# A change to a kernel

A Trainium2 kernel in raw Bass. Each change is traced through the code before it is run; then its result is given, and at the end why.

## The inputs

From the reference program:

~~~python
kernel_name = 'mk_flamingo_gated_d2_seqx_r4_a01b9a'
~~~

The reference program's inputs, by name, type and shape:

~~~text
x: float32 [4, 512, 256]
ctx_1024: float32 [4, 512, 256]
mask_BxS2_bf1: bool [4, 512]
mask_Bx1xSxS2_if1: int32 [4, 1, 512, 512]
g_xattn: float32 [2]
g_ffn: float32 [2]
L0_xattn_Wq: float32 [256, 256]
L0_xattn_bq: float32 [256]
L0_xattn_Wk: float32 [256, 256]
L0_xattn_bk: float32 [256]
L0_xattn_Wv: float32 [256, 256]
L0_xattn_bv: float32 [256]
L0_xattn_Wp: float32 [256, 256]
L0_xattn_bp: float32 [256]
L0_ffn_w1: float32 [1024, 256]
L0_ffn_b1: float32 [1024]
L0_ffn_w2: float32 [256, 1024]
L0_ffn_b2: float32 [256]
L1_xattn_W_q: float32 [256, 256]
L1_xattn_b_q: float32 [256]
L1_xattn_W_k: float32 [256, 256]
L1_xattn_b_k: float32 [256]
L1_xattn_W_v: float32 [256, 256]
L1_xattn_b_v: float32 [256]
L1_xattn_W_o: float32 [256, 256]
L1_xattn_b_o: float32 [256]
L1_ffn_w_router: float32 [8, 256]
L1_ffn_w1_stack: float32 [8, 256, 256]
L1_ffn_w2_stack: float32 [8, 256, 256]
L1_ffn_ws1: float32 [512, 256]
L1_ffn_ws2: float32 [256, 512]
~~~

## The kernel

This version passes the check below. Parts that the changes do not touch are left out, as marked.

~~~python
from contextlib import ExitStack
import numpy as np
import concourse.bass as bass
from concourse import mybir
F32 = mybir.dt.float32
BF16 = mybir.dt.bfloat16
I32 = mybir.dt.int32
U32 = mybir.dt.uint32
U16 = mybir.dt.uint16
U8 = mybir.dt.uint8
ALU = mybir.AluOpType
ACT = mybir.ActivationFunctionType
AX = mybir.AxisListType
P = 128
B, S, D = 4, 512, 256
HEADS, HD = 16, 16
NT = S // P
KT = D // P
HID = 1024
HT = HID // P
EXPERTS, EF, SF = 8, 256, 512
UNITS = EXPERTS + 1
EPS = 1e-5
# ... lines 24 to 39 stand in the diff
def unit_start(e):
# ... lines 41 to 77 stand in the diff
    with ctx:
        def sb(name, shape, dt=F32):
            return ctx.enter_context(nc.sbuf_tensor(name, shape, dt))
        def sem(name):
            return ctx.enter_context(nc.semaphore(name))
        x = sb("x_tok", [P, B * NT, D])
        big = sb("operands", [P, 2 * 2 * HEADS * S], BF16)
        q_op = big[:, 0:2 * HEADS * S].rearrange("p (s h n) -> p s h n", s=2, h=HEADS)
        k_op = big[:, 2 * HEADS * S:].rearrange("p (s h n) -> p s h n", s=2, h=HEADS)
        probs = sb("probs", [P, 2, 4, S])
        parts = sb("parts", [P, ITEMS, 3, S], BF16)
        ctx_k = sb("ctx_k", [P, KT, S])
        ctx_v = sb("ctx_v", [P, KT, S])
        xn = sb("xn", [P, NT, D])
        xnT = sb("xnT", [P, KT, S])
# ... lines 93 to 99 stand in the diff
        o_feat = sb("o_feat", [P, KT, S])
        w_att = sb("w_att", [P, 4, KT, D])
        bqk = sb("bqk", [P, 2, ITEMS])
        bv_bc = sb("bv_bc", [P, D])
# ... lines 104 to 107 left out
        ident = sb("ident", [P, P])
# ... lines 109 to 114 left out
        tok_gate = sb("tok_gate", [P, B * NT])
        mrow8 = sb("mrow8", [1, S], U8)
        mask_row = sb("mask_row", [1, S], BF16)
        stats = sb("stats", [P, NT, 6])
# ... lines 119 to 126 stand in the diff
        rot_tmp = m_stage[:, 0, :].bitcast(F32)
        m_on = sb("m_on", [P, NT, S], BF16)
        m_add_q = sb("m_add_q", [P, 2, NT, S], BF16)
        m_add_k = sb("m_add_k", [P, 3, NT, S], BF16)
        row_any = sb("row_any", [P, 2, NT])
        any_bc, any_big = tables[:, 0, :], tables[:, 1, :]
        junk = v_tmp[:, 0, :].bitcast(BF16)
        ps = ctx.enter_context(nc.psum_tensor("ps", [P, 8, S], F32))
        ST_BANK, MAX_BANK, PV_BANK, A_BANK, B_BANK = (0, 1, 2), (3, 4), 5, 6, 7
        x_in = [sem(f"x_in{n}") for n in range(B)]
        const_in = sem("const_in")
        w_in = sem("w_in")
        const_ok = sem("const_ok")
        gate_ok = sem("gate_ok")
        chain = sem("dve_chain")
        ln_done = sem("ln_done")
        a_filled, a_drained = sem("a_filled"), sem("a_drained")
        b_filled, b_drained = sem("b_filled"), sem("b_drained")
        ctxk_in, ctxv_in = sem("ctxk_in"), sem("ctxv_in")
# ... lines 146 to 152 stand in the diff
        max_filled, max_drained = sem("max_filled"), sem("max_drained")
        st_filled, exp_done = sem("st_filled"), sem("exp_done")
        pv_done, heads_out = sem("pv_done"), sem("heads_out")
        v_ready = sem("v_ready")
        m_split = sem("m_split")
        key_ok = sem("key_ok")
        x_upd = sem("x_upd")
        mstage_in = sem("mstage_in")
        m_stage_free = sem("m_stage_free")
        rows_in = sem("rows_in")
        out_done = sem("out_done")
        m_ready = sem("m_ready")
# ... lines 165 to 176 stand in the diff
            "ln", "t_filled", "t_drained", "u_filled", "u_drained", "h_ready", "d_filled", "d_drained",
            "w_in", "w_ok", "r_filled", "g_diff", "g_exp", "gate", "x_done")) for l in range(2)]
        FROM_ONE = {"pe": ("t_filled", "d_filled"), "act": ("t_drained", "u_drained"), "dve": ("d_drained", "gate")}
        def count_from_one(eng, who):
            for l in range(2):
                for k in FROM_ONE[who]:
                    eng.sem_inc(ff[l][k], 1)
        alpha_ok = sem("alpha_ok")
        w2_sums = sem("w2_sums")
        stood = sem("stood")
        chain0, chain1 = sem("dve_chain_ff0"), sem("dve_chain_ff1")
        U_BANK, D_BANK, T_BANK, R_BANK = (0, 1, 2, 3), (4, 5), 6, 7
# ... lines 189 to 195 left out
        w2_abs = fview[:, 12288:12288 + HT * D].rearrange("p (k n) -> p k n", k=HT)
# ... lines 197 to 206 left out
        top = sb("top", [P, NT, 8])
        top_i = sb("top_i", [P, NT, 8], U32)
        top_f = sb("top_f", [P, NT, 2])
        g_w = sb("g_w", [P, NT, 4])
# ... lines 211 to 217 stand in the diff
            def load(dst, src, s):
                sp.dma_start(dst, src).then_inc(s, 16)
            def load_weights(l):
                if l:
                    sp.wait_ge(b_drained, B_END[0])
                    sp.wait_ge(x_upd, 2 * B)
# ... lines 224 to 226 left out
                load(bv_bc[:, :], d[f"l{l}_bv"].partition_broadcast(P), w_in)
                load(bo_bc[:, :], d[f"l{l}_bo"].partition_broadcast(P), w_in)
            def load_ctx(dst, n, s):
                load(dst[:, :, :], d["ctxT"][n].rearrange("(k p) n -> p k n", p=P), s)
# ... lines 231 to 285 stand in the diff
                    sp.wait_ge(maskrow, g)
                load(mrow8[:, :], d["mask_row"][n:n + 1, :], mrow_in)
            load(x[:, 0:NT, :], d["x"][0].rearrange("(t p) n -> p t n", p=P), x_in[0])
            load(ident[:, :], d["ident"], const_in)
# ... lines 290 to 296 left out
            load_weights(0)
            ctx_k_load(0, 0)
            for n in range(1, B):
                load(x[:, n * NT:(n + 1) * NT, :], d["x"][n].rearrange("(t p) n -> p t n", p=P), x_in[n])
# ... lines 301 to 337 stand in the diff
                    load(w1_s, d["w1T"].rearrange("(k p) n -> p k n", p=P), w)
                    load(w1_n, d["w1"].rearrange("(k p) n -> p k n", p=P), w)
                    load(w2_s, d["w2T"].rearrange("(k p) n -> p k n", p=P), w)
                    load(b1_col[:, :], d["b1"], w)
# ... lines 342 to 348 left out
            with sp.Fori(0, B) as n:
                sp.wait_ge(ff[1]["d_drained"], 1 + n * 2 * UNITS + 2 * UNITS)
                sp.dma_start(out[bass.ds(n, 1), :, :].rearrange("a (t p) n -> p (a t) n", p=P),
                             x[:, bass.ds(n * NT, NT), :]).then_inc(out_done, 16)
# ... lines 353 to 359 stand in the diff
            pool.tensor_copy(ident_b[:, :], ident[:, :]).then_inc(const_ok, 1)
            def attention(l):
                for _, kind, n, k in plans[l]:
# ... lines 363 to 369 stand in the diff
                            pool.wait_ge(split_done, item)
                        pool.tensor_tensor(rest[:, :], src, parts[:, k, 0, :], ALU.subtract).then_inc(rest_done, 1)
                    if kind == "D":
                        pool.wait_ge(mid_done, item + 1)
                        pool.wait_ge(rest_done, item + 1)
                        pool.tensor_tensor(parts[:, k, 2, :], rest[:, :], parts[:, k, 1, :],
                                           ALU.subtract).then_inc(split_done, 1)
# ... lines 377 to 379 left out
            with pool.Fori(0, B) as n:
                for e in range(UNITS):
                    for t in range(unit_tiles(e)):
# ... lines 383 to 385 left out
                        pool.tensor_tensor(h, h, h, ALU.mult).then_inc(s["h_ready"], 1)
        @block.scalar
        def _(act):
# ... lines 389 to 391 left out
            def attention(l):
                for e in plans[l]:
# ... lines 394 to 404 left out
                    if kind == "STEP":
                        G = STEPS * g + k
# ... lines 407 to 473 left out
        def _(pe):
            def bank_a(e):
                if a_order[e] > 1:
                    pe.wait_ge(a_drained, a_order[e] - 1)
                return ps[:, A_BANK, :]
            def bank_b(e):
# ... lines 480 to 498 stand in the diff
                mm = pe.matmul(ps[:, ST_BANK[o % 3], :], k_op[0:ST_K, sl, h, kt * P:(kt + 1) * P],
                               q_op[0:ST_K, sl, h, :], start=True, stop=(l == 0))
                if l:
                    mm = pe.matmul(ps[:, ST_BANK[o % 3], :], ident_b[:, :], m_add_k[:, g % 3, kt, :],
                                   start=False, stop=True)
                mm.then_inc(st_filled, 1)
            def value_product(g, s):
                G, kt = STEPS * g + s, s % 4
                if s == 0:
                    pe.wait_ge(v_ready, g + 1)
                pe.wait_ge(exp_done, 4 * G + 4)
# ... lines 510 to 516 stand in the diff
                for e in plans[l]:
                    _, kind, n, k = e
                    g = batch(l, n)
                    if kind == "T":
                        bank = bank_a(e)
                        pe.wait_ge(ln_done, g + 1)
# ... lines 523 to 529 stand in the diff
                            mm = pe.matmul(bank, ones_b[:, :], m_on[:, t, :], start=(t == 0), stop=(t == NT - 1))
                        mm.then_inc(b_filled, 1)
                    if kind == "J":
# ... lines 533 to 542 stand in the diff
                        mm.then_inc(a_filled, 1)
                    if kind == "R":
                        bank = bank_b(e)
                        pe.wait_ge(a_drained, a_order[(l, "J", n, k)])
# ... lines 547 to 557 stand in the diff
                        for t in range(2):
                            tok = (2 * k + t) * P
                            for c in range(KT):
                                mm = pe.matmul(bank[:, t * D:(t + 1) * D], ctx_v[:, c, tok:tok + P],
# ... lines 562 to 582 stand in the diff
                        bank = bank_b(e)
                        pe.wait_ge(heads_out, 4 * g + k + 1)
                        for t in range(NT):
                            mm = pe.transpose(bank[:, t * P:(t + 1) * P], o_heads[:, k % 2, t * P:(t + 1) * P],
                                              ident[:, :])
                        mm.then_inc(b_filled, 1)
                    if kind == "OF":
                        bank = bank_a(e)
                        pe.wait_ge(b_drained, b_order[(l, "OT", n, 3)])
                        for t in range(NT):
                            mm = pe.transpose(bank[:, t * P:(t + 1) * P], o_tok[:, t, k * P:(k + 1) * P], ident[:, :])
                        mm.then_inc(a_filled, 1)
                    if kind == "OP":
                        bank = bank_b(e)
                        pe.wait_ge(a_drained, a_order[(l, "OF", n, 1)])
# ... lines 598 to 616 left out
            def up0(n):
                s = ff[0]
                pe.wait_ge(s["t_drained"], 1 + n * KT + KT)
                for t in range(HT):
                    pe.wait_ge(s["u_drained"], 1 + n * HT + max(0, t - 3))
                    for c in range(KT):
                        mm = pe.matmul(ps[:, U_BANK[t % 4], :], w1_s[:, c, t * P:(t + 1) * P], xnT[:, c, :],
                                       start=(c == 0), stop=(c == KT - 1))
                    mm.then_inc(s["u_filled"], 1)
            def down0(n):
                s = ff[0]
                pe.wait_ge(s["u_drained"], 1 + n * HT + HT)
                for half in range(2):
                    pe.wait_ge(s["d_drained"], 1 + n * 2)
                    for t in range(2):
                        tok = (2 * half + t) * P
                        for c in range(HT):
                            mm = pe.matmul(ps[:, D_BANK[half], t * D:(t + 1) * D], hid[:, c, tok:tok + P],
                                           w2_s[:, c, :], start=(c == 0), stop=(c == HT - 1))
# ... lines 636 to 648 stand in the diff
            pe.wait_ge(alpha_ok, 2)
            with pe.Fori(0, B - 1) as n:
                up0(n)
                tokens(s, n + 1)
# ... lines 653 to 655 left out
            pe.wait_ge(s["u_drained"], 1 + HT * B)
            pe.wait_ge(s["d_drained"], 1 + 2 * B)
            pe.wait_ge(s["t_drained"], 1 + KT * B)
# ... lines 659 to 661 left out
            def route(n):
                pe.wait_ge(s["t_drained"], 1 + n * KT + KT)
# ... lines 664 to 704 left out
        def _(dve):
            links = [0]
            def link(ins):
                links[0] += 1
                ins.then_inc(chain, 1)
                dve.wait_ge(chain, links[0])
# ... lines 711 to 734 left out
            def attention(l):
                for e in plans[l]:
                    _, kind, n, k = e
                    g = batch(l, n)
                    item = ITEMS * g + k
                    if kind == "LN":
                        if l == 0:
                            dve.wait_ge(x_in[n], 16)
                        else:
                            dve.wait_ge(ff[0]["x_done"], 2 * n + 2)
                        if n:
                            dve.wait_ge(a_filled, a_order[(l, "T", n - 1, 1)])
                        elif l:
# ... lines 748 to 754 stand in the diff
                            dve.wait_ge(rest_done, item)
                        dve.tensor_tensor(rot_tmp, ps[:, B_BANK, :], sin_t, ALU.mult).then_inc(b_drained, 1)
                        link(dve.tensor_tensor(rotated[:, :], f[:, k, :], cos_t, ALU.mult))
# ... lines 758 to 808 stand in the diff
                            dve.wait_ge(v_ready, g + 1)
                        else:
                            link(last)
                    if kind == "OT":
                        dve.wait_ge(b_filled, b_order[e])
                        if g and k == 0:
                            pl, pn = divmod(g - 1, B)
                            dve.wait_ge(a_filled, a_order[(pl, "OF", pn, 1)])
                        heads = ps[:, B_BANK, :].rearrange("p (t j c) -> p t j c", t=NT, j=4)
                        link(dve.reciprocal(rec[:, :, :].unsqueeze(3), heads[:, :, :, HD:HD + 1]))
                        dve.tensor_tensor(o_tok[:, :, 64 * k:64 * k + 64].rearrange("p t (j c) -> p t j c", j=4),
                                          heads[:, :, :, 0:HD], rec[:, :, :].unsqueeze(3).to_broadcast([P, NT, 4, HD]),
                                          ALU.mult).then_inc(b_drained, 1)
                    if kind == "OP":
                        dve.wait_ge(b_filled, b_order[e])
                        dve.tensor_tensor(upd[:, :, :], ps[:, B_BANK, :].rearrange("p (t n) -> p t n", t=2),
                                          bo_bc[:, :].unsqueeze(1).to_broadcast([P, 2, D]), ALU.add).then_inc(b_drained, 1)
                        dve.wait_ge(b_drained, b_order[e])
                        for t in range(2):
                            r = n * NT + 2 * k + t
                            gt = tok_gate[:, r:r + 1] if l == 0 else tanhg[:, 1:2]
                            last = dve.scalar_tensor_tensor(x[:, r, :], upd[:, t, :], gt, x[:, r, :], ALU.mult, ALU.add)
                        last.then_inc(x_upd, 1)
                        dve.wait_ge(x_upd, 2 * g + k + 1)
# ... lines 833 to 871 stand in the diff
                    dve.tensor_reduce(to, bank, AX.X, ALU.max).then_inc(max_drained, 1)
                else:
                    dve.wait_ge(max_drained, o)
                    dve.tensor_tensor_reduce(junk, bank, m_add_q[:, (g - B) % 2, qt, :], 1.0, LOWEST,
# ... lines 876 to 882 stand in the diff
            attention(0)
            def ff_norm(s, l, n, count):
                dve.wait_ge(x_upd, n * 2 + 2 + 2 * B * l)
                dve.wait_ge(s["t_filled"], 1 + n * KT)
                layer_norm(x[:, bass.ds(n * NT, NT), :], count).then_inc(s["ln"], 1)
            s = ff[0]
            dve.wait_ge(a_filled, A_END[0])
# ... lines 890 to 892 left out
            dve.tensor_scalar(alpha1[:, :], alpha1[:, :], 1.0 / D, None, ALU.mult).then_inc(alpha_ok, 1)
            dve.wait_ge(w2_sums, 1)
            dve.tensor_scalar(alpha2[:, :], ps[:, D_BANK[0], 0:D], 1.0 / HID, None, ALU.mult).then_inc(alpha_ok, 1)
# ... lines 896 to 975 left out
    rot = np.zeros((P, P), np.float32)
# ... lines 977 to 986 left out
def kernel(x, ctx_1024, mask_BxS2_bf1, mask_Bx1xSxS2_if1, g_xattn, g_ffn,
# ... lines 988 to 993 left out
    A = np.asarray
    key_mask = A(mask_BxS2_bf1).view(np.uint8)
    pair_mask = A(mask_Bx1xSxS2_if1)[:, 0]
    arrays = {
        "x": A(x), "ctxT": A(ctx_1024).transpose(0, 2, 1), "g_xattn": A(g_xattn), "g_ffn": A(g_ffn),
# ... lines 999 to 1008 stand in the diff
        "we2T": A(L1_ffn_w2_stack).transpose(0, 2, 1), "ws1T": A(L1_ffn_ws1).T, "ws2T": A(L1_ffn_ws2).T,
        **tables_of_shape(),
    }
# ... lines 1012 to 1019 left out
~~~

## The check

Each version is built for the chip and then run in the instruction-level simulator with its race detector on. The run must end, and the outputs must be finite and agree with the reference within bounds. A version can fail by a data race, a semaphore race, a deadlock, NaN or inf, wrong values, a read of memory that it has not written, or a refusal by the build. The simulator fills memory that was never written with NaN and refuses most reads of bytes that still belong to an earlier tile.

## Change 1, to the kernel above

~~~diff
--- before.py
+++ after.py
@@ -24,16 +24,17 @@
 BIG = 1e30
 LOWEST = -3e38
 SCALE = HD ** -0.5
-VW = 32
+VW = HD + 1
 PARTS = 6 * HD
 MAX_K = PARTS + 1
 ST_K = MAX_K + 3
 Q_PART = [0, 1, 2, 0, 1, 0]
 K_PART = [0, 0, 0, 1, 1, 2]
 ITEMS = 4
-READS = 2 * (3 + 6) + 1
+FILLS = (6 + 6 + 1, 6 + 6)
 CONSTS = 8
 LN_LINKS, GATE_LINKS = 21, 20
+LAG = 6
 STEPS = 16
 def unit_tiles(e):
     return (SF if e == 0 else EF) // P
@@ -41,37 +42,51 @@
     return sum(unit_tiles(j) for j in range(e))
 TILES = unit_start(UNITS)
 def plan_layer(masked):
-    def prep_at(n, s):
-        rot = not masked
-        table = {
-            0: [("LN", 0)], 2: [("T", 0), ("T", 1)] + ([("C", 0)] if masked else []),
-            3: [("J", 0)], 4: [("J", 1)] + ([("R", 0)] if rot else []),
-            5: [("H", 0)], 6: [("J", 2), ("D", 0)] + ([("R", 1)] if rot else []),
-            7: [("H", 1)], 8: [("J", 3), ("D", 1)] + ([("R", 2)] if rot else []),
-            9: [("H", 2)], 10: [("D", 2)] + ([("R", 3)] if rot else []),
-            11: [("H", 3)], 13: [("D", 3)],
-        }
-        return [(kind, n, k) for kind, k in table.get(s, [])] if n < B else []
-    plan = []
-    for s in range(STEPS):
-        plan += prep_at(0, s)
-    for s in range(STEPS):
-        plan += [("MAX", 0, s)] + prep_at(1, s)
-    plan.append(("M", 0, 0))
-    for n in range(B):
-        plan += [("V", n, 0), ("V", n, 1)]
-        for s in range(STEPS):
-            plan.append(("STEP", n, s))
-            if s and s % 4 == 0:
-                plan.append(("E", n, s // 4 - 1))
-            if s > 4 and s % 4 == 1:
-                plan.append(("OT", n, s // 4 - 1))
-            plan += prep_at(n + 2, s)
-        plan.append(("PV", n, STEPS - 1))
-        plan.append(("E", n, 3))
-        if n + 1 < B:
-            plan.append(("M", n + 1, 0))
-        plan += [("OT", n, 3), ("OF", n, 0), ("OF", n, 1), ("OP", n, 0), ("OP", n, 1)]
+    rot = not masked
+    prep = {2: [("LN", 0)], 3: [("T", 0), ("T", 1)], 4: [("J", 0)], 5: [("J", 1)], 6: [("H", 0)],
+            7: [("D", 0), ("H", 1)], 8: [("D", 1)], 9: [("J", 2)], 10: [("J", 3)],
+            11: [("H", 2)], 12: [("D", 2), ("H", 3)], 13: [("D", 3)]}
+    if rot:
+        for at, k in ((5, 0), (6, 1), (10, 2), (11, 3)):
+            prep[at] = [("R", k)] + prep[at] if at in (6, 11) else prep[at] + [("R", k)]
+        prep[6] = [("H", 0), ("R", 1)]
+        prep[11] = [("H", 2), ("R", 3)]
+    else:
+        for at, k in ((8, 0), (10, 1), (11, 2), (12, 3)):
+            prep[at] = prep.get(at, []) + [("C", k)]
+        prep[12] = [("C", 3)]
+        prep[13] = [("C", 4), ("H", 2)]
+        prep[14] = [("D", 2), ("H", 3)]
+        prep[15] = [("D", 3)]
+        prep[11] = [("C", 2)]
+    plan = [(kind, 0, k) for v in sorted(prep) for kind, k in prep[v]]
+    plan += [("F", 0, 0), ("F", 0, 1), ("V", 0, 0), ("V", 0, 1)]
+    for q in range(-LAG, B * STEPS + 5):
+        if q < 0:
+            plan.append(("MAX", 0, q + LAG))
+        elif q < B * STEPS:
+            plan.append(("STEP", q // STEPS, q % STEPS))
+        if q == B * STEPS:
+            plan.append(("PV", B - 1, STEPS - 1))
+        done = q + LAG - 1
+        if 0 <= done < B * STEPS and done % 4 == 3:
+            plan.append(("M", done // STEPS, done % STEPS // 4))
+        if q >= 4 and q % 4 == 0 and q <= B * STEPS:
+            plan.append(("E", (q - 1) // STEPS, (q - 1) % STEPS // 4))
+        if q >= 5 and q % 4 == 1 and q <= B * STEPS + 1:
+            plan.append(("OT", (q - 2) // STEPS, (q - 2) % STEPS // 4))
+        n, s = q // STEPS, q % STEPS
+        if n >= 1:
+            plan += {2: [("OF", n - 1, 0), ("OF", n - 1, 1)], 3: [("OP", n - 1, 0)], 4: [("OP", n - 1, 1)]}.get(s, [])
+        if n + 1 < B and q >= 0 and s in (13, 14):
+            plan.append(("V", n + 1, s - 13))
+        if 0 <= q and n + 2 < B:
+            plan += [(kind, n + 2, k) for kind, k in prep.get(s, [])]
+        plan += [(kind, 1, k) for kind, k in prep.get(q + 8, [])]
+        if n >= 1 and n + 1 < B and s in (0, 2):
+            plan.append(("F", n + 1, s // 2))
+        if q in (8, 9):
+            plan.append(("F", 1, q - 8))
     return plan
 def bass_flamingo(nc, d, out):
     ctx = ExitStack()
@@ -93,7 +108,7 @@
         f = sb("f", [P, ITEMS, S])
         rotated = sb("rotated", [P, S])
         rest = sb("rest", [P, S])
-        values = sb("values", [P, NT, HEADS, VW])
+        values = sb("values", [P, 2, NT, HEADS, VW])
         v_tmp = sb("v_tmp", [P, 2, D])
         o_tok = sb("o_tok", [P, NT, D])
         o_heads = sb("o_heads", [P, 2, S])
@@ -119,8 +134,8 @@
         mv = sb("mv", [P, NT, 2])
         nw = sb("nw", [P, 4, NT])
         max_q = sb("max_q", [P, HEADS * NT])
-        m_rest = sb("m_rest", [HEADS * NT, 2, P])
-        m_parts = sb("m_parts", [HEADS * NT, 3, P], BF16)
+        m_rest = sb("m_rest", [4 * NT, 2, P])
+        m_parts = sb("m_parts", [4 * NT, 2, 3, P], BF16)
         rec = sb("rec", [P, NT, 4])
         upd = v_tmp
         m_stage = sb("m_stage", [P, 2, S], I32)
@@ -146,7 +161,7 @@
         hi_done, mid_done = sem("hi_done"), sem("mid_done")
         rest_done, split_done = sem("rest_done"), sem("split_done")
         spill = [sem(f"spill{i}") for i in range(ITEMS)]
-        slot_in = [sem(f"slot_in{i}") for i in range(2)]
+        slot_in = [[sem(f"slot_in{i}{h}") for h in range(2)] for i in range(2)]
         maxrow_in = [sem(f"maxrow_in{i}") for i in range(2)]
         maskrow = sem("maskrow")
         mrow_in = sem("mrow_in")
@@ -165,12 +180,12 @@
         plans = [[(l, *e) for e in plan_layer(masked=l == 1)] for l in range(2)]
         plan = plans[0] + plans[1]
         a_order = {e: j + 1 for j, e in enumerate(e for e in plan if e[1] in ("T", "J", "OF"))}
-        b_order = {e: j + 1 for j, e in enumerate(e for e in plan if e[1] in ("R", "V", "M", "OT", "OP", "C"))}
+        b_order = {e: j + 1 for j, e in enumerate(e for e in plan if e[1] in ("R", "V", "M", "OT", "OP") or e[1:4:2] == ("C", 4))}
         A_END, B_END = [], []
         for l in range(2):
             A_END.append(max(v for e, v in a_order.items() if e[0] == l))
             B_END.append(max(v for e, v in b_order.items() if e[0] == l))
-        scratch = nc.dram_tensor("qk_parts", [2 * B * ITEMS, 8, 3, HD, S], BF16, kind="Internal").ap()
+        scratch = nc.dram_tensor("qk_parts", [2 * B * ITEMS, 8, HD, 3, S], BF16, kind="Internal").ap()
         def batch(l, n):
             return l * B + n
         ff = [dict((k, sem(f"ff{l}_{k}")) for k in (
@@ -211,7 +226,7 @@
         hot = sb("hot", [P, 2, EXPERTS])
         gate = sb("gate", [P, NT, UNITS])
         iota_e = sb("iota_e", [P, EXPERTS])
-        ones_f = sb("ones_f", [P, P])
+        ones_f = sb("ones_f", [P, HEADS])
         block = ctx.enter_context(nc.Block())
         @block.sync
         def _(sp):
@@ -231,55 +246,45 @@
             def ctx_k_load(l, n):
                 if batch(l, n):
                     pl, pn = divmod(batch(l, n) - 1, B)
-                    sp.wait_ge(a_filled, a_order[(pl, "J", pn, 3)])
+                    sp.wait_ge(a_filled, a_order[(pl, "J", pn, 1)])
                 load_ctx(ctx_k, n, ctxk_in)
             def ctx_v_load(l, n):
                 if batch(l, n):
                     pl, pn = divmod(batch(l, n) - 1, B)
                     sp.wait_ge(b_filled, b_order[(pl, "V", pn, 1)])
                 load_ctx(ctx_v, n, ctxv_in)
-            def mask_loads(n):
-                for j in range(4):
-                    if n or j:
-                        sp.wait_ge(m_stage_free, 4 * n + j)
-                    src = d["mask_q"] if j < 2 else d["mask_k"]
-                    h = j % 2
-                    load(m_stage[:, :, :], src[n].rearrange("(t p) k -> p t k", p=P)[:, 2 * h:2 * h + 2, :],
-                         mstage_in)
-            def spill_parts(l, n):
-                g = batch(l, n)
-                for it in range(ITEMS):
-                    sp.wait_ge(split_done, ITEMS * g + it + 1)
-                    sp.wait_ge(mid_done, ITEMS * g + it + 1)
-                    for j in range(3):
-                        load(scratch[ITEMS * g + it, :, j, :, :], parts[:, it, j, :], spill[it])
-            def fill_slot(l, n):
-                g = batch(l, n)
+            def mask_load(n, j):
+                if n or j:
+                    sp.wait_ge(m_stage_free, 4 * n + j)
+                else:
+                    sp.wait_ge(b_drained, B_END[0])
+                src = d["mask_q"] if j < 2 else d["mask_k"]
+                h = j % 2
+                load(m_stage[:, :, :], src[n].rearrange("(t p) k -> p t k", p=P)[:, 2 * h:2 * h + 2, :], mstage_in)
+            def spill_parts(g, k):
+                sp.wait_ge(split_done, ITEMS * g + k + 1)
+                load(scratch[ITEMS * g + k].rearrange("h d j n -> (h d) j n"), parts[:, k, :, :], spill[k])
+            def fill_slot(g, half):
                 sl = g % 2
                 if g >= 2:
                     sp.wait_ge(st_filled, 64 * (g - 1))
-                sp.wait_ge(maskrow, g + 1)
-                load(k_op[PARTS:PARTS + 1, sl, :, :], mask_row[:, :].unsqueeze(1).to_broadcast([1, HEADS, S]), slot_in[sl])
-                for it in range(ITEMS):
-                    sp.wait_ge(spill[it], 48 * (g + 1))
-                    src, h0 = scratch[ITEMS * g + it], 8 * (it % 2)
-                    if it < 2:
-                        r0 = 0
-                        for k in (3, 2, 1):
-                            load(q_op[r0:r0 + k * HD, sl, h0:h0 + 8, :],
-                                 src[:, 0:k, :, :].rearrange("h j d n -> (j d) h n"), slot_in[sl])
-                            r0 += k * HD
-                    else:
-                        for b, j in enumerate(K_PART):
-                            load(k_op[b * HD:(b + 1) * HD, sl, h0:h0 + 8, :],
-                                 src[:, j, :, :].rearrange("h d n -> d h n"), slot_in[sl])
-            def fill_max_rows(l, n):
-                g = batch(l, n)
-                sp.wait_ge(m_split, g + 1)
+                arrives = slot_in[sl][half]
+                if half == 0:
+                    sp.wait_ge(maskrow, g + 1)
+                    load(k_op[PARTS:PARTS + 1, sl, :, :], mask_row[:, :].unsqueeze(1).to_broadcast([1, HEADS, S]), arrives)
+                for item, operand, order in ((half, k_op, K_PART), (2 + half, q_op, Q_PART)):
+                    sp.wait_ge(spill[item], 16 * (g + 1))
+                    src = scratch[ITEMS * g + item]
+                    for b, j in enumerate(order):
+                        load(operand[b * HD:(b + 1) * HD, sl, 8 * half:8 * half + 8, :],
+                             src[:, :, j, :].rearrange("h d n -> d h n"), arrives)
+            def fill_max_rows(g, gg):
+                mg = 4 * g + gg
+                sp.wait_ge(m_split, mg + 1)
                 for j in range(3):
                     r = MAX_K + j
-                    load(q_op[r:r + 1, g % 2, :, :].rearrange("p h (t n) -> p (h t) n", n=P), m_parts[:, j, :],
-                         maxrow_in[g % 2])
+                    load(q_op[r:r + 1, g % 2, 4 * gg:4 * gg + 4, :].rearrange("p h (t n) -> p (h t) n", n=P),
+                         m_parts[:, mg % 2, j, :], maxrow_in[mg % 2])
             def row_mask(l, n):
                 g = batch(l, n)
                 if g:
@@ -301,37 +306,28 @@
             for l in range(2):
                 if l:
                     load_weights(1)
-                    ctx_k_load(1, 0)
-                row_mask(l, 0)
-                ctx_v_load(l, 0)
-                if l:
-                    mask_loads(0)
+                    mask_load(0, 0)
                     sp.wait_ge(ff[0]["d_filled"], 1 + 2 * B)
                 load(q_op[PARTS:MAX_K, :, :, :].bitcast(U16), d["ones_row"][0:1], rows_in)
                 load(k_op[PARTS:ST_K, :, :, :].bitcast(U16), d["ones_row"], rows_in)
                 sp.wait_ge(rows_in, 32 * (l + 1))
-                spill_parts(l, 0)
-                fill_slot(l, 0)
-                ctx_k_load(l, 1)
-                if l:
-                    mask_loads(1)
-                row_mask(l, 1)
-                spill_parts(l, 1)
-                fill_slot(l, 1)
-                fill_max_rows(l, 0)
-                for n in range(B):
-                    if n + 1 < B:
+                ctx_v_load(l, 0)
+                for _, kind, n, k in plans[l]:
+                    g = batch(l, n)
+                    if kind == "LN":
+                        if g:
+                            ctx_k_load(l, n)
+                        row_mask(l, n)
+                    if kind == "C" and k < 4 and (k < 3 or n + 1 < B):
+                        mask_load(n + (k == 3), (k + 1) % 4)
+                    if kind == "D":
+                        spill_parts(g, k)
+                    if kind == "F":
+                        fill_slot(g, k)
+                    if kind == "M":
+                        fill_max_rows(g, k)
+                    if kind == "V" and k == 1 and n + 1 < B:
                         ctx_v_load(l, n + 1)
-                    if n + 2 < B:
-                        ctx_k_load(l, n + 2)
-                        if l:
-                            mask_loads(n + 2)
-                        row_mask(l, n + 2)
-                        spill_parts(l, n + 2)
-                    if n + 1 < B:
-                        fill_max_rows(l, n + 1)
-                    if n + 2 < B:
-                        fill_slot(l, n + 2)
                 sp.wait_ge(st_filled, 64 * B * (l + 1))
                 w = ff[l]["w_in"]
                 if l == 0:
@@ -353,7 +349,6 @@
             sp.wait_ge(out_done, 16 * B)
         @block.gpsimd
         def _(pool):
-            pool.memset(values[:, :, :, :], 0.0).then_inc(const_ok, 1)
             pool.memset(ones_b[:, :], 1.0).then_inc(const_ok, 1)
             pool.memset(ones_f[:, :], 1.0).then_inc(const_ok, 1)
             pool.wait_ge(const_in, 16 * CONSTS)
@@ -363,7 +358,7 @@
                     g = batch(l, n)
                     item = ITEMS * g + k
                     if kind == "H":
-                        src = f[:, k, :] if l == 1 and k >= 2 else rotated[:, :]
+                        src = f[:, k, :] if l == 1 and k < 2 else rotated[:, :]
                         pool.wait_ge(hi_done, item + 1)
                         if item:
                             pool.wait_ge(mid_done, item)
@@ -480,19 +475,21 @@
                 if b_order[e] > 1:
                     pe.wait_ge(b_drained, b_order[e] - 1)
                 return ps[:, B_BANK, :]
-            def max_scores(g, s, qt):
+            def max_scores(l, q, qt):
+                g, s = l * B + q // STEPS, q % STEPS
                 o, sl = 64 * g + 4 * s + qt, g % 2
-                if s == 0 and qt == 0:
-                    pe.wait_ge(slot_in[sl], 16 * READS * (g // 2 + 1))
+                if s % 8 == 0 and qt == 0:
+                    pe.wait_ge(slot_in[sl][s // 8], 16 * FILLS[s // 8] * (g // 2 + 1))
                 if o >= 2:
                     pe.wait_ge(max_drained, o - 1)
                 pe.matmul(ps[:, MAX_BANK[o % 2], :], q_op[0:MAX_K, sl, s, qt * P:(qt + 1) * P],
                           k_op[0:MAX_K, sl, s, :], start=True, stop=True).then_inc(max_filled, 1)
             def scores(l, g, s, j):
                 o, sl, h, kt = 64 * g + 4 * s + j, g % 2, 4 * (s // 4) + j, s % 4
-                if s == 0 and j == 0:
-                    pe.wait_ge(maxrow_in[sl], 48 * (g // 2 + 1))
-                    if l:
+                if kt == 0 and j == 0:
+                    mg = 4 * g + s // 4
+                    pe.wait_ge(maxrow_in[mg % 2], 48 * (mg // 2 + 1))
+                    if l and s == 0:
                         pe.wait_ge(m_ready, g - B + 1)
                 if o >= 3:
                     pe.wait_ge(exp_done, o - 2)
@@ -510,7 +507,7 @@
                 if kt == 0 and G:
                     pe.wait_ge(heads_out, G // 4)
                 for j in range(4):
-                    mm = pe.matmul(ps[32 * j:32 * j + VW, PV_BANK, :], values[:, kt, 4 * (s // 4) + j, :],
+                    mm = pe.matmul(ps[32 * j:32 * j + VW, PV_BANK, :], values[:, g % 2, kt, 4 * (s // 4) + j, :],
                                    probs[:, G % 2, j, :], start=(kt == 0), stop=(kt == 3))
                 mm.then_inc(pv_done, 1)
             def attention(l):
@@ -523,7 +520,7 @@
                         for t in range(NT):
                             mm = pe.transpose(bank[:, t * P:(t + 1) * P], xn[:, t, k * P:(k + 1) * P], ident[:, :])
                         mm.then_inc(a_filled, 1)
-                    if kind == "C":
+                    if kind == "C" and k == 4:
                         bank = bank_b(e)
                         pe.wait_ge(m_stage_free, 4 * n + 4)
                         for t in range(NT):
@@ -533,10 +530,10 @@
                         bank = bank_a(e)
                         if k == 0:
                             pe.wait_ge(w_in, 16 * 7 * (l + 1))
+                            pe.wait_ge(ctxk_in, 16 * (g + 1))
+                        if k == 2:
                             pe.wait_ge(a_drained, a_order[(l, "T", n, 1)])
-                        if k == 2:
-                            pe.wait_ge(ctxk_in, 16 * (g + 1))
-                        src, w, ft = (xnT if k < 2 else ctx_k), k // 2, k % 2
+                        src, w, ft = (xnT if k >= 2 else ctx_k), 1 - k // 2, k % 2
                         for c in range(KT):
                             mm = pe.matmul(bank, w_att[:, w, c, ft * P:(ft + 1) * P], src[:, c, :],
                                            start=(c == 0), stop=(c == KT - 1))
@@ -547,11 +544,11 @@
                         pe.matmul(bank, rot_m[:, :], f[:, k, :], start=True, stop=True).then_inc(b_filled, 1)
                     if kind == "MAX":
                         for qt in range(NT):
-                            max_scores(g, k, qt)
+                            max_scores(l, k, qt)
                     if kind == "M":
                         bank = bank_b(e)
-                        pe.wait_ge(max_drained, 64 * (g + 1))
-                        pe.transpose(bank[0:HEADS * NT, 0:P], max_q[:, :], ident[:, :]).then_inc(b_filled, 1)
+                        pe.wait_ge(max_drained, 64 * g + 16 * (k + 1))
+                        pe.transpose(bank[0:4 * NT, 0:P], max_q[:, 16 * k:16 * k + 16], ident[:, :]).then_inc(b_filled, 1)
                     if kind == "V":
                         bank = bank_b(e)
                         pe.wait_ge(ctxv_in, 16 * (g + 1))
@@ -562,21 +559,23 @@
                                                w_att[:, 2, c, :], start=(c == 0), stop=(c == KT - 1))
                         mm.then_inc(b_filled, 1)
                     if kind == "STEP":
-                        ahead = n + 1 < B
+                        q = STEPS * n + k
+                        ahead = q + LAG
+                        has_max = ahead < B * STEPS
                         scores(l, g, k, 0)
                         scores(l, g, k, 1)
-                        if ahead:
-                            max_scores(g + 1, k, 0)
+                        if has_max:
+                            max_scores(l, ahead, 0)
                         scores(l, g, k, 2)
-                        if ahead:
-                            max_scores(g + 1, k, 1)
-                        if k:
-                            value_product(g, k - 1)
-                        if ahead:
-                            max_scores(g + 1, k, 2)
+                        if has_max:
+                            max_scores(l, ahead, 1)
+                        if q:
+                            value_product(l * B + (q - 1) // STEPS, (q - 1) % STEPS)
+                        if has_max:
+                            max_scores(l, ahead, 2)
                         scores(l, g, k, 3)
-                        if ahead:
-                            max_scores(g + 1, k, 3)
+                        if has_max:
+                            max_scores(l, ahead, 3)
                     if kind == "PV":
                         value_product(g, k)
                     if kind == "OT":
@@ -636,13 +635,13 @@
                     mm.then_inc(s["d_filled"], 1)
             count_from_one(pe, "pe")
             pe.wait_ge(const_in, 16 * CONSTS)
-            pe.wait_ge(const_ok, 4)
+            pe.wait_ge(const_ok, 3)
             attention(0)
             leave_attention(0)
             s = ff[0]
             pe.wait_ge(s["w_ok"], 1)
             for c in range(HT):
-                mm = pe.matmul(ps[:, D_BANK[0], 0:D], ones_f[:, :], w2_abs[:, c, :], start=(c == 0), stop=(c == HT - 1))
+                mm = pe.matmul(ps[:, D_BANK[0], 0:D], ones_f[:, 0:1].to_broadcast([P, P]), w2_abs[:, c, :], start=(c == 0), stop=(c == HT - 1))
             mm.then_inc(w2_sums, 1)
             tokens(s, 0)
             pe.wait_ge(s["w_ok"], 3)
@@ -748,7 +747,7 @@
                             dve.wait_ge(ff[0]["t_filled"], 1 + KT * B)
                         layer_norm(x[:, n * NT:(n + 1) * NT, :], link).then_inc(ln_done, 1)
                     if kind == "C":
-                        mask_batch(e, n)
+                        mask_piece(e, n, k)
                     if kind == "R":
                         dve.wait_ge(b_filled, b_order[e])
                         if item:
@@ -758,51 +757,53 @@
                         dve.wait_ge(b_drained, b_order[e])
                         link(dve.tensor_tensor(rotated[:, :], rotated[:, :], rot_tmp, ALU.add))
                     if kind == "H":
-                        if k == 0:
-                            key_mask_row(l, g)
                         dve.wait_ge(a_drained, a_order[(l, "J", n, k)])
                         if g:
-                            dve.wait_ge(spill[k], 48 * g)
-                        if l and k < 2:
+                            dve.wait_ge(spill[k], 16 * g)
+                        if l and k >= 2:
                             dve.wait_ge(rest_done, item)
                             link(dve.tensor_tensor(rotated[:, :], f[:, k, :], any_bc, ALU.mult))
-                        src = f[:, k, :] if l and k >= 2 else rotated[:, :]
+                        src = f[:, k, :] if l and k < 2 else rotated[:, :]
                         dve.tensor_copy(parts[:, k, 0, :], src).then_inc(hi_done, 1)
                     if kind == "D":
                         dve.wait_ge(rest_done, item + 1)
                         dve.tensor_copy(parts[:, k, 1, :], rest[:, :]).then_inc(mid_done, 1)
+                        if k == ITEMS - 1:
+                            key_mask_row(l, g)
                     if kind == "MAX":
                         for qt in range(NT):
-                            row_max(l, g, k, qt)
-                    if kind == "STEP" and n + 1 < B:
+                            row_max(l, k, qt)
+                    if kind == "STEP" and STEPS * n + k + LAG < B * STEPS:
                         for qt in range(NT):
-                            row_max(l, g + 1, k, qt)
+                            row_max(l, STEPS * n + k + LAG, qt)
                     if kind == "M":
+                        mg = 4 * g + k
                         dve.wait_ge(b_filled, b_order[e])
-                        if g:
-                            dve.wait_ge(maxrow_in[(g - 1) % 2], 48 * ((g - 1) // 2 + 1))
-                        dve.tensor_scalar(m_rest[:, 0, :], ps[0:HEADS * NT, B_BANK, 0:P], -1.0, None,
+                        if mg >= 2:
+                            dve.wait_ge(maxrow_in[mg % 2], 48 * (mg // 2))
+                        dve.tensor_scalar(m_rest[:, 0, :], ps[0:4 * NT, B_BANK, 0:P], -1.0, None,
                                           ALU.mult).then_inc(b_drained, 1)
                         dve.wait_ge(b_drained, b_order[e])
-                        link(dve.tensor_copy(m_parts[:, 0, :], m_rest[:, 0, :]))
-                        link(dve.tensor_tensor(m_rest[:, 1, :], m_rest[:, 0, :], m_parts[:, 0, :], ALU.subtract))
-                        link(dve.tensor_copy(m_parts[:, 1, :], m_rest[:, 1, :]))
-                        dve.tensor_tensor(m_parts[:, 2, :], m_rest[:, 1, :], m_parts[:, 1, :],
+                        part = m_parts[:, mg % 2, :, :]
+                        link(dve.tensor_copy(part[:, 0, :], m_rest[:, 0, :]))
+                        link(dve.tensor_tensor(m_rest[:, 1, :], m_rest[:, 0, :], part[:, 0, :], ALU.subtract))
+                        link(dve.tensor_copy(part[:, 1, :], m_rest[:, 1, :]))
+                        dve.tensor_tensor(part[:, 2, :], m_rest[:, 1, :], part[:, 1, :],
                                           ALU.subtract).then_inc(m_split, 1)
-                        dve.wait_ge(m_split, g + 1)
+                        dve.wait_ge(m_split, mg + 1)
                     if kind == "V":
                         dve.wait_ge(b_filled, b_order[e])
-                        if g and k == 0:
-                            dve.wait_ge(pv_done, STEPS * g)
+                        if g >= 2 and k == 0:
+                            dve.wait_ge(pv_done, STEPS * (g - 1))
                         dve.tensor_tensor(v_tmp[:, :, :], ps[:, B_BANK, :].rearrange("p (t n) -> p t n", t=2),
                                           bv_bc[:, :].unsqueeze(1).to_broadcast([P, 2, D]), ALU.add).then_inc(b_drained, 1)
                         dve.wait_ge(b_drained, b_order[e])
                         for t in range(2):
                             tile = 2 * k + t
                             on = key_on[:, n * NT + tile:n * NT + tile + 1] if l == 0 else 1.0
-                            dve.tensor_scalar(values[:, tile, :, 0:HD], v_tmp[:, t, :].rearrange("p (h c) -> p h c", h=HEADS),
+                            dve.tensor_scalar(values[:, g % 2, tile, :, 0:HD], v_tmp[:, t, :].rearrange("p (h c) -> p h c", h=HEADS),
                                               on, None, ALU.mult)
-                            last = dve.tensor_scalar(values[:, tile, :, HD:HD + 1], ones_f[:, 0:HEADS].unsqueeze(2),
+                            last = dve.tensor_scalar(values[:, g % 2, tile, :, HD:HD + 1], ones_f[:, 0:HEADS].unsqueeze(2),
                                                      on, None, ALU.mult)
                         if k:
                             last.then_inc(v_ready, 1)
@@ -833,39 +834,40 @@
             def key_mask_row(l, g):
                 dve.wait_ge(mrow_in, 16 * (g + 1))
                 if g:
-                    dve.wait_ge(slot_in[(g - 1) % 2], 16 * READS * ((g - 1) // 2 + 1))
+                    dve.wait_ge(slot_in[(g - 1) % 2][0], 16 * FILLS[0] * ((g - 1) // 2 + 1))
                 ops = (-1.0, BIG, ALU.add, ALU.mult) if l == 0 else (0.0, None, ALU.mult)
                 dve.tensor_scalar(mask_row[:, :], mrow8[:, :], *ops).then_inc(maskrow, 1)
-            def mask_batch(e, n):
-                for h in range(2):
-                    dve.wait_ge(mstage_in, 16 * (4 * n + h + 1))
+            def mask_piece(e, n, k):
+                if k < 4:
+                    h = k % 2
+                    dve.wait_ge(mstage_in, 16 * (4 * n + k + 1))
+                    if k == 0 and n:
+                        dve.wait_ge(m_ready, n)
                     dve.tensor_scalar(m_on[:, 2 * h:2 * h + 2, :], m_stage[:, :, :], 0.0, None,
                                       ALU.not_equal).then_inc(m_stage_free, 1)
-                dve.wait_ge(m_stage_free, 4 * n + 2)
-                link(dve.tensor_reduce(row_any[:, 0, :], m_on[:, :, :], AX.X, ALU.max))
-                link(dve.tensor_scalar(row_any[:, 1, :], row_any[:, 0, :], BIG, None, ALU.mult))
-                for t in range(NT):
-                    last = dve.tensor_scalar(m_add_q[:, n % 2, t, :], m_on[:, t, :], -1.0, row_any[:, 1, t:t + 1],
-                                             ALU.add, ALU.mult)
-                link(last)
-                for h in range(2):
-                    dve.wait_ge(mstage_in, 16 * (4 * n + 2 + h + 1))
-                    last = dve.tensor_scalar(m_on[:, 2 * h:2 * h + 2, :], m_stage[:, :, :], 0.0, None,
-                                             ALU.not_equal).then_inc(m_stage_free, 1)
-                dve.wait_ge(m_stage_free, 4 * n + 4)
-                dve.wait_ge(b_filled, b_order[e])
-                dve.tensor_scalar(any_bc, ps[:, B_BANK, :], 1.0, None, ALU.min).then_inc(b_drained, 1)
-                dve.wait_ge(b_drained, b_order[e])
-                link(dve.tensor_scalar(any_big, any_bc, BIG, None, ALU.mult))
-                for t in range(NT):
-                    last = dve.scalar_tensor_tensor(m_add_k[:, (B + n) % 3, t, :], m_on[:, t, :], -1.0, any_big,
-                                                    ALU.add, ALU.mult)
-                last.then_inc(m_ready, 1)
-            def row_max(l, g, h, qt):
+                if k == 1:
+                    dve.wait_ge(m_stage_free, 4 * n + 2)
+                    link(dve.tensor_reduce(row_any[:, 0, :], m_on[:, :, :], AX.X, ALU.max))
+                    link(dve.tensor_scalar(row_any[:, 1, :], row_any[:, 0, :], BIG, None, ALU.mult))
+                    for t in range(NT):
+                        last = dve.tensor_scalar(m_add_q[:, n % 2, t, :], m_on[:, t, :], -1.0, row_any[:, 1, t:t + 1],
+                                                 ALU.add, ALU.mult)
+                    link(last)
+                if k == 4:
+                    dve.wait_ge(b_filled, b_order[e])
+                    dve.tensor_scalar(any_bc, ps[:, B_BANK, :], 1.0, None, ALU.min).then_inc(b_drained, 1)
+                    dve.wait_ge(b_drained, b_order[e])
+                    link(dve.tensor_scalar(any_big, any_bc, BIG, None, ALU.mult))
+                    for t in range(NT):
+                        last = dve.scalar_tensor_tensor(m_add_k[:, (B + n) % 3, t, :], m_on[:, t, :], -1.0, any_big,
+                                                        ALU.add, ALU.mult)
+                    last.then_inc(m_ready, 1)
+            def row_max(l, q, qt):
+                g, h = l * B + q // STEPS, q % STEPS
                 o = 64 * g + 4 * h + qt
-                if h == 0 and qt == 0 and g:
+                if h % 4 == 0 and qt == 0 and g:
                     pl, pn = divmod(g - 1, B)
-                    dve.wait_ge(b_filled, b_order[(pl, "M", pn, 0)])
+                    dve.wait_ge(b_filled, b_order[(pl, "M", pn, h // 4)])
                 dve.wait_ge(max_filled, o + 1)
                 to, bank = max_q[:, 4 * h + qt:4 * h + qt + 1], ps[:, MAX_BANK[o % 2], :]
                 if l == 0:
@@ -876,7 +878,8 @@
                                              ALU.add, ALU.max, to).then_inc(max_drained, 1)
             count_from_one(dve, "dve")
             dve.wait_ge(const_in, 16 * CONSTS)
-            dve.wait_ge(const_ok, 4)
+            dve.wait_ge(const_ok, 3)
+            link(dve.memset(ps[:, PV_BANK, :], 0.0))
             link(dve.tensor_copy(key_on[:, :], km8[:, :]))
             dve.wait_ge(gate_ok, 1)
             link(dve.tensor_scalar(tok_gate[:, :], key_on[:, :], tanhg[:, 0:1], None, ALU.mult))
@@ -999,10 +1002,10 @@
         "mask_col": key_mask.reshape(B * NT, P).T, "mask_row": key_mask,
         "mask_q": pair_mask, "mask_k": pair_mask.transpose(0, 2, 1),
         "l0_wq": A(L0_xattn_Wq).T, "l0_wk": A(L0_xattn_Wk).T, "l0_wv": A(L0_xattn_Wv).T, "l0_wo": A(L0_xattn_Wp).T,
-        "l0_bqk": np.concatenate([A(L0_xattn_bq).reshape(KT, P), A(L0_xattn_bk).reshape(KT, P)]).T,
+        "l0_bqk": np.concatenate([A(L0_xattn_bk).reshape(KT, P), A(L0_xattn_bq).reshape(KT, P)]).T,
         "l0_bv": A(L0_xattn_bv), "l0_bo": A(L0_xattn_bp),
         "l1_wq": A(L1_xattn_W_q), "l1_wk": A(L1_xattn_W_k), "l1_wv": A(L1_xattn_W_v), "l1_wo": A(L1_xattn_W_o),
-        "l1_bqk": np.concatenate([A(L1_xattn_b_q).reshape(KT, P), A(L1_xattn_b_k).reshape(KT, P)]).T,
+        "l1_bqk": np.concatenate([A(L1_xattn_b_k).reshape(KT, P), A(L1_xattn_b_q).reshape(KT, P)]).T,
         "l1_bv": A(L1_xattn_b_v), "l1_bo": A(L1_xattn_b_o),
         "w1": A(L0_ffn_w1), "w1T": A(L0_ffn_w1).T, "b1": A(L0_ffn_b1).reshape(HT, P).T, "w2T": A(L0_ffn_w2).T, "b2": A(L0_ffn_b2),
         "w_router": A(L1_ffn_w_router).T, "we1T": A(L1_ffn_w1_stack).transpose(0, 2, 1),
~~~

### Trace

1. Hunks in order.
 - Constants: `VW` 17, `FILLS` (13, 12), `LAG` 6.
 - `plan_layer` is rewritten on a running step `q`, with C in five pieces.
 - `values` gets two slots. `m_rest` shrinks to 16 partitions and `m_parts` gets two slots. `slot_in` becomes 2x2.
 - `b_order` counts only C piece 4. `scratch` layout becomes (h, d, j, n). `ones_f` becomes [P, 16].
 - SP: loads follow the plan (`mask_load`, `spill_parts`, `fill_slot`, `fill_max_rows`).
 - Pool: the `values` memset goes; the H source test flips.
 - PE: `max_scores` runs by `q`; waits on `slot_in` and `maxrow_in`; value slots; J order; M per four heads; `ones_f` broadcast.
 - DVE: `mask_piece`, H, D (key row moved there), M, V, `row_max`, and a memset of the PV bank.
 - Host: `bqk` halves are swapped.

2. Space. `values` goes from 8192 to 8704 bytes per partition, `m_parts` from 768 to 1536, `ones_f` from 512 to 64. Net growth is 832 bytes; that is small and the total is not printed.

3. PV bank. Do rows 17 to 31 of each quadrant reach the transposes unwritten? `link(dve.memset(ps[:, PV_BANK, :], 0.0))` writes all 128 partitions in fp32, which the Trainium skill page "PSUM — Partial Sum Buffer" allows VectorE. The first product waits `v_ready`, raised later by DVE. The four matmuls use separate quadrants, so each `start` clears only its own bits.

4. Fill counts. Half 0 makes 1 + 6 + 6 = 13 DMAs and half 1 makes 12, matching `FILLS`. PE waits 208 for g=0 and 416 for g=2 on slot 0 half 0. `spill_parts` is one DMA, +16; fills and H wait 16*(g+1) and 16*g. The scratch axes (h, d, j, n) match `(h d) j n`. These agree.

5. Values and max rows. V for g=2 waits `pv_done` 16, all of g=0, which used slot 0. M with mg=2 waits `maxrow_in[0]` 48, the three row loads of mg=0; PE for mg=2 waits 96. Both hold. J swaps weights through `1 - k // 2`, and the host swaps the biases with it.

6. Plan of layer 0. The keys are 2 LN, 3 T, 4 J0, 5 J1 R0, 6 H0 R1, 7 D0 H1, 8 D1, 9 J2, 10 J3 R2, 11 H2 R3, 12 D2 H3, 13 D3. Batch 1 takes key q+8 and batch 2 takes key q from q=0. D3 of batch 1 falls at q=5, H0 of batch 2 at q=6. Items therefore stay in order: the pool's `mid_done` wait of 8 for H(2,0) is met by D(1,3).

7. The R entries of step 6, on key 6. The list is overwritten as `[("H", 0), ("R", 1)]`: H0 reads `rotated` after R0 and R1 then waits `rest_done` before rewriting it. R0 is at key 5, so that holds.

8. SP in layer 0. At q=2, LN(2) runs `row_mask`, whose printed line is `sp.wait_ge(maskrow, g)` with g=2. The second increment comes from `key_mask_row` at D(1,3), q=5. Does anything up to q=5 need a later SP load? The plan puts M(0,1) before LN at q=2, so its rows were already queued. `ctx_k_load` for batch 2 precedes `row_mask`. Batch 1 has J3, R2, H2, R3, D2, H3 and D3 left, which need no new SP load. The wait ends.

9. Plan of layer 1. After the overwrites the keys are 8 D1 C0, 9 J2, 10 J3 C1, 11 C2, 12 C3, 13 C4 H2, 14 D2 H3, 15 D3. Batch 1 thus has C1 at q=2, C2 at q=3, C3 at q=4, C4 H2 at q=5, D2 H3 at q=6 and D3 at q=7. Batch 2 has LN at q=2, and within one q the `n + 2` preparation is appended before the `q + 8` one.

10. SP at layer 1, q=2. LN(2) has g = 4 + 2 = 6, so SP waits `maskrow` >= 6. The increments are four from layer 0, the fifth from D(0,3), the sixth from D(1,3) at q=7. Can DVE reach q=7 while SP stands here? Mask loads are issued by SP on C entries: `mask_load(n + (k == 3), (k + 1) % 4)`. Piece j=2 of batch 1 is loaded at C(1,1), which follows LN(2) in the same q. So SP has not issued it.

11. DVE meanwhile. C(1,0) and C(1,1) find their data: piece 0 was loaded at C(0,3), piece 1 at C(1,0), q=0. At q=3, C(1,2) runs `dve.wait_ge(mstage_in, 16 * (4 * n + k + 1))` = 16*7 = 112. Loads issued are four for batch 0 and two for batch 1, so the semaphore stops at 96. DVE cannot go on to D(1,3). SP waits on DVE for `maskrow` 6, and DVE waits on SP for `mstage_in` 112: a closed cycle on every schedule. `mrow_in` does not break it, since the missing event is the DVE instruction itself.

12. Would anything else raise `maskrow`? The only printed increment is in `key_mask_row`, now called under `if k == ITEMS - 1` of D. The old code called it at H with k=0, much earlier in the batch. No other source is printed.

13. A second ordering fault lies behind it. At q=6 H(2,0) precedes D(1,2) and H(1,3). Pool for item 24 waits `mid_done` 24, which needs D(1,3); that needs `rest_done` 24 from pool's H(1,3), queued behind item 24 on the in-order pool stream. That would also hang.

14. Remaining place: in layer 1 `junk` aliases `upd`. At q=19, OP follows the last `row_max` with only a `b_filled` wait, while PE has waited only to `max_drained` o-1, so that write pair looks unordered. It is later than q=3 of the same layer and is not reached.

15. Weighing: counts, slots and layer 0 close. Layer 1 stops at its third step past zero, with SP held at LN(2) and DVE at C(1,2), whatever the timing. The possible overwrite of step 14 lies behind the stop. The forecast is a deadlock.

Verdict before the run: it deadlocks (chance of passing: 4 in 100).

### Result

The version failed with a data race.

~~~text
RaceCondition: Single-core race (core 0)
WRITE(operands) without proper synchronization with prior op READ(operands) which is DVE instruction #792, but this WRITE is only synchronized with DVE instructions through #786. The current op is SDMA packets on HWDGE queue of SP (qSPDynamicHW) engines 0,1,2,3 (#211 on engine 0).
Prior Instruction I-8834 : DVE TensorTensor wait:S[ff0_d_filled]>=9 out=[dt.float32@v_tmp_set:[[512, 128], [1, 512]]] in=[dt.float32@ps_set+2560:[[4096, 128], [1, 512]], dt.float32@operands_set+14336:[[16384, 128], [0, 2], [1, 256]]] op=AluOpType.mult  update:S[ff0_d_drained]++1
Current Instruction I-334 :  SP DMACopy out=[dt.uint16@operands_set+3162112:[[32768, 4], [1, 16384]]] in=[dt.uint16@in_ones_row_set:[[16384, 4], [1, 16384]]] queue=qSPDynamicHW mode=Copy oob_is_err=True cce_op=AluOpType.bypass single_packet=False ant_dge_precooked=True  update:S[rows_in]+=16
~~~

## Trying a fix

The prior access, I-8834, is the layer 0 feed-forward drain on DVE: it waits `ff0_d_filled` >= 9, reads `operands` at 14336 and raises `ff0_d_drained`. The current access, SP's I-334, writes `ones_row` into the same tensor. Its guard is `sp.wait_ge(ff[0]["d_filled"], 1 + 2 * B)`, also 9, which proves only that PE filled the bank; hence DVE is known through #786, not #792. The old `mask_loads(0)` waited for layer 1 DVE pieces first; the change hoisted only `mask_load(0, 0)`. SP must wait for `d_drained` 9, and for `x_done` 8, which likely covers later reads too. Steps 10, 11 and 13 hold: masked batch 1 must start two steps earlier. Step 14's `junk` write also precedes V, so `row_max` must wait for it.

~~~diff
--- before.py
+++ after.py
@@ -62,4 +62,6 @@
     plan = [(kind, 0, k) for v in sorted(prep) for kind, k in prep[v]]
     plan += [("F", 0, 0), ("F", 0, 1), ("V", 0, 0), ("V", 0, 1)]
+    early = 8 if rot else 10
+    plan += [(kind, 1, k) for at in range(2, early - LAG) for kind, k in prep[at]]
     for q in range(-LAG, B * STEPS + 5):
         if q < 0:
@@ -83,5 +85,5 @@
         if 0 <= q and n + 2 < B:
             plan += [(kind, n + 2, k) for kind, k in prep.get(s, [])]
-        plan += [(kind, 1, k) for kind, k in prep.get(q + 8, [])]
+        plan += [(kind, 1, k) for kind, k in prep.get(q + early, [])]
         if n >= 1 and n + 1 < B and s in (0, 2):
             plan.append(("F", n + 1, s // 2))
@@ -308,5 +310,6 @@
                     load_weights(1)
                     mask_load(0, 0)
-                    sp.wait_ge(ff[0]["d_filled"], 1 + 2 * B)
+                    sp.wait_ge(ff[0]["d_drained"], 1 + 2 * B)
+                    sp.wait_ge(ff[0]["x_done"], 2 * B)
                 load(q_op[PARTS:MAX_K, :, :, :].bitcast(U16), d["ones_row"][0:1], rows_in)
                 load(k_op[PARTS:ST_K, :, :, :].bitcast(U16), d["ones_row"], rows_in)
@@ -877,4 +880,6 @@
                     dve.tensor_tensor_reduce(junk, bank, m_add_q[:, (g - B) % 2, qt, :], 1.0, LOWEST,
                                              ALU.add, ALU.max, to).then_inc(max_drained, 1)
+                if l:
+                    dve.wait_ge(max_drained, o + 1)
             count_from_one(dve, "dve")
             dve.wait_ge(const_in, 16 * CONSTS)
~~~

SP now writes the rows only after the last DVE drain and update; both counts, 9 and 8, are already awaited elsewhere, so they are reachable. In layer 1 batch 1 has C2 at q=1, C3 at q=2 and D3 at q=5, so LN(2) on SP can end and H(2,0) at q=6 keeps item order. No space is added. The risk is an unprinted ACT wait or another alias in layer 1, which has not been run yet. Chance of passing: 70 in 100.

The patched version passed the check.

The pass confirms that the reported race is gone and that layer 1 now ends; the patched version was not run on a chip. The `d_drained` wait cures the reported pair. The `x_done` wait rests on left-out lines. The earlier batch 1 and the wait in `row_max` were tested only together with it. The try names V as a reason for the wait in `row_max`, but V does not need it: at q=13 `OT` and at q=14 `M` come between `row_max` and V, and in each DVE waits on a later instruction of its own. The pair that needs it is `row_max` and OP. The patch takes back no part of the change; in layer 1 `LN` and `T` of batch 1 now precede the first `MAX`.

## Why change 1 failed

The rule is the message's: a buffer that compute instructions read may be overwritten by a DMA only behind their completion, and a semaphore that starts the reader does not give that. The `m_stage_free` waits of `mask_loads(0)` gave it before.

A chip is exposed too: the Trainium skill's overview says that engines are ordered only by semaphores, so DVE can read overwritten operands.

The trace in hindsight. No step visited the layer boundary on SP. Step 1 noted that "loads follow the plan", but the waits inside the removed `mask_loads(0)` were never listed, and the surviving `d_filled` wait was never set against the DVE reads it had to outlast, whose own lines are left out. The printed diff showed both: those of `mask_loads` among the removed lines, the `d_filled` wait as an unchanged line.

Steps 10, 11 and 13 hold on a recount. Step 15 ranked the cycle as the first failure, yet the row loads come before layer 1's plan on SP. The hang itself was not run; the patched version puts D(1,3) at q=5, ahead of H(2,0) at q=6.

Step 14 holds by the printed waits: nothing orders the last `row_max` of q=19 before the write of `upd` in OP. That fault was not run either.

To carry over. When loads with their waits are moved out of a phase boundary, list what those waits ordered. Check that the wait left before a reused buffer is overwritten can end only after the last reader has completed, and does not merely count the event that starts that reader.
